# A change to a kernel

A Trainium2 kernel in raw Bass. Each change is traced through the code before it is run; then its result is given, and at the end why.

## The inputs

From the reference program:

~~~python
kernel_name = 'mk_cond_resid_d2_seqx_r4_1a746b'
_drawn_inputs = setup_inputs
def setup_inputs(seed: int=0):
    np.random.seed(seed)
    _w = jnp.asarray
    def _rec_inputs():
        import jax
        import jax.numpy as jnp
        _rk = jax.random.key(seed)
        x = -7.109e-05 + 0.9999 * jax.random.normal(jax.random.fold_in(_rk, 1), (32, 64, 512), jnp.float32)
        _lenS = 64 - jax.random.randint(jax.random.fold_in(_rk, 7), (32,), 0, max(1, 64 // 4) + 1, jnp.int32)
        _lenS2 = 64 - jax.random.randint(jax.random.fold_in(_rk, 8), (32,), 0, max(1, 64 // 4) + 1, jnp.int32)
        itok_B_1_198 = jax.random.randint(jax.random.fold_in(_rk, 11), (32,), 1, 199, jnp.int32)
        itok_B_0_6 = jax.random.randint(jax.random.fold_in(_rk, 12), (32,), 0, 7, jnp.int32)
        return (x, itok_B_1_198, itok_B_0_6)
    x, itok_B_1_198, itok_B_0_6 = _rec_inputs()
    def _L0_cond_setup():
        import jax, jax.numpy as jnp
        import numpy as np
        B, C, T = (128, 64, 512)
        S, D = (200, 64)
        key = jax.random.key(seed)
        k1, k2, k3 = jax.random.split(key, 3)
        x = jax.random.normal(k1, (B, C, T), dtype=jnp.float32)
        conditions = jax.random.randint(k2, (B,), 0, S, dtype=jnp.int64)
        weights = jax.random.normal(k3, (S, C, D), dtype=jnp.float32) / jnp.sqrt(jnp.float32(C))
        return {'x': x, 'conditions': conditions, 'weights': weights}
    _L0_cond_all = _L0_cond_setup()
    _L0_cond_in = {k: v for k, v in _L0_cond_all.items() if k in ('weights',)}
    del _L0_cond_all
    def _L1_cond_setup():
        import jax, jax.numpy as jnp
        import numpy as np
        B, T, D_IN, D_OUT = (16, 512, 512, 512)
        N_ADAPTERS, RANK = (8, 16)
        key = jax.random.key(seed)
        k_x, k_w, k_a, k_b, k_s, k_idx = jax.random.split(key, 6)
        x = jax.random.normal(k_x, (B, T, D_IN), dtype=jnp.float32)
        W = jax.random.normal(k_w, (D_OUT, D_IN), dtype=jnp.float32) * (1.0 / np.sqrt(D_IN))
        A = jax.random.normal(k_a, (N_ADAPTERS, RANK, D_IN), dtype=jnp.float32) * 0.02
        Bm = jax.random.normal(k_b, (N_ADAPTERS, D_OUT, RANK), dtype=jnp.float32) * 0.02
        scalings = jnp.ones((N_ADAPTERS,), dtype=jnp.float32)
        adapter_idx = jax.random.randint(k_idx, (B,), 0, N_ADAPTERS, dtype=jnp.int32)
        return {'x': x, 'W': W, 'A': A, 'Bm': Bm, 'scalings': scalings, 'adapter_idx': adapter_idx}
    _L1_cond_all = _L1_cond_setup()
    _L1_cond_in = {k: v for k, v in _L1_cond_all.items() if k in ('W', 'A', 'Bm', 'scalings')}
    del _L1_cond_all
    return {'x': x, 'itok_B_1_198': itok_B_1_198, 'itok_B_0_6': itok_B_0_6, 'L0_cond_weights': _L0_cond_in['weights'], 'L1_cond_W': _L1_cond_in['W'], 'L1_cond_A': _L1_cond_in['A'], 'L1_cond_Bm': _L1_cond_in['Bm'], 'L1_cond_scalings': _L1_cond_in['scalings']}
def setup_inputs(seed=0):
    import zlib
    import numpy as np
    out = dict(_drawn_inputs(seed))
    spreads = {'L1_cond_scalings': (1.0, 0.2)}
    factors = {}
    for name, (base, spread) in spreads.items():
        noise = np.random.default_rng([zlib.crc32(name.encode()), seed]).standard_normal(out[name].shape)
        drawn = base * np.exp(spread * noise) if base else spread * noise
        out[name] = jnp.asarray(drawn.astype(out[name].dtype))
    for name, factor in factors.items():
        out[name] = (out[name] * factor).astype(out[name].dtype)
    return out
~~~

## The kernel

This version passes the check below.

~~~python
from contextlib import ExitStack
import concourse.bass as bass
from concourse import mybir
def adapted_residual_kernel(nc, x, indices, w0, w_t, a_t, b_t, scalings, b_parts, out):
    fp32 = mybir.dt.float32
    fp32r = mybir.dt.float32r
    int32 = mybir.dt.int32
    ALU = mybir.AluOpType
    ACT = mybir.ActivationFunctionType
    ds = bass.ds
    SAMPLES, C, T = x.shape
    P = 128
    PER = P // C
    TILES = SAMPLES // PER
    PAIRS = TILES // 2
    K = T // P
    ADAPTERS, RANK, OUT = b_t.shape
    AC = PER * RANK
    ROW = AC + OUT + AC
    HALF = (OUT + AC) // 2
    GROUPS = 4
    BANK = 512
    TURN = 6
    WARM_UP = 18
    FIRST = (AC, 0)
    OUT0 = (HALF, HALF - AC)
    SKIP0 = (0, AC)
    LOW_RANK_AT = ((1, HALF - AC), (0, 0))
    ctx = ExitStack()
    with ctx:
        def sb(name, shape, dt):
            return ctx.enter_context(nc.sbuf_tensor(name, shape, dt))
        def ps(name, shape):
            return ctx.enter_context(nc.psum_tensor(name, shape, fp32))
        def sem(name):
            return ctx.enter_context(nc.semaphore(name))
        index_sb = sb("index_sb", [1, 2, SAMPLES], int32)
        x_sb = sb("x_sb", [P, 2, T], fp32)
        w0_sb = sb("w0_sb", [P, 2, P], fp32)
        ident = sb("ident", [P, P], fp32)
        w_raw = sb("w_raw", [P, K, OUT], fp32)
        moving = sb("moving", [P, 2, K, ROW], fp32r)
        a_raw = sb("a_raw", [P, ADAPTERS, K * RANK], fp32)
        a_table = sb("a_table", [P, ADAPTERS, 2, K * RANK], fp32r)
        b_first = sb("b_first", [P, 2, OUT], fp32)
        b_first_high = sb("b_first_high", [P, 2, OUT], fp32r)
        scales = sb("scales", [P, ADAPTERS], fp32)
        scale_first = sb("scale_first", [P, 2], fp32)
        scale_low = sb("scale_low", [P, 2], fp32)
        scale_sb = sb("scale_sb", [P, 1], fp32)
        b_raw = sb("b_raw", [P, OUT], fp32)
        b_split = sb("b_split", [P, 2, OUT], fp32r)
        b_table = sb("b_table", [C, ADAPTERS, OUT], fp32)
        b_stack = sb("b_stack", [P, 2, OUT], fp32r)
        y_high = sb("y_high", [P, 2, K * P], fp32r)
        y_low = sb("y_low", [P, 2, K * P], fp32r)
        warm = sb("warm", [1, 2], fp32)
        mask = sb("mask", [P, AC], fp32)
        low_rows = sb("low_rows", [P, 1], fp32)
        low_rank = sb("low_rank", [P, AC], fp32)
        low_rank_split = sb("low_rank_split", [P, P], fp32r)
        low_rank_t = sb("low_rank_t", [P, 2, P], fp32r)
        out_sb = sb("out_sb", [P, TILES, OUT], fp32)
        y_ps = [ps(f"y_ps{i}", [P, K * P]) for i in range(2)]
        acc_ps = [[ps(f"acc_ps{i}_{j}", [P, BANK]) for j in range(2)] for i in range(2)]
        turn_ps = ps("turn_ps", [P, P])
        start_ps = ps("start_ps", [P, K // 2 * P])
        index_loaded = sem("index_loaded")
        first_x_loaded = sem("first_x_loaded")
        tile_loaded = [sem("even_tile_loaded"), sem("odd_tile_loaded")]
        w_loaded = [sem(f"w_loaded{j}") for j in range(2)]
        a_loaded = sem("a_loaded")
        b_loaded = sem("b_loaded")
        w0_cleared = sem("w0_cleared")
        ident_step = sem("ident_step")
        ident_ready = sem("ident_ready")
        warm_ready = sem("warm_ready")
        mask_ready = sem("mask_ready")
        split_cleared = sem("split_cleared")
        w_diag = sem("w_diag")
        w_high_ready = sem("w_high_ready")
        w_low_ready = sem("w_low_ready")
        a_high_ready = sem("a_high_ready")
        a_ready = sem("a_ready")
        b_high_ready = sem("b_high_ready")
        b_low_ready = sem("b_low_ready")
        b_part_stored = [sem("b_high_stored"), sem("b_low_stored")]
        b_table_loaded = sem("b_table_loaded")
        scales_loaded = sem("scales_loaded")
        b_first_loaded = [sem("b_first_loaded0"), sem("b_first_loaded1")]
        low_rows_ready = sem("low_rows_ready")
        scale_first_ready = sem("scale_first_ready")
        b_first_high_ready = sem("b_first_high_ready")
        w0_ready = sem("w0_ready")
        a_cols_ready = sem("a_cols_ready")
        b_stack_ready = sem("b_stack_ready")
        last_bank0_done = sem("last_bank0_done")
        y_done = sem("y_done")
        y_half_done = sem("y_half_done")
        y_high_ready = sem("y_high_ready")
        y_half_high_ready = sem("y_half_high_ready")
        y_half_low_ready = sem("y_half_low_ready")
        y_low_ready = sem("y_low_ready")
        main_done = sem("main_done")
        low_rank_done = sem("low_rank_done")
        masked = sem("masked")
        split_high = sem("split_high")
        split_ready = sem("split_ready")
        turned = sem("turned")
        low_rank_ready = sem("low_rank_ready")
        acc_done = sem("acc_done")
        out0_ready = sem("out0_ready")
        out1_ready = sem("out1_ready")
        stored = sem("stored")
        LOADED = 16 * (1 + PER)
        block = ctx.enter_context(nc.Block())
        def read_indices(eng, kind, t, count, tiles=1):
            _, values = nc.values_load_multi_w_load_instructions(
                index_sb[0:1, kind, ds(PER * t, PER * tiles)], engines=(eng.engine,), min_val=0, max_val=count - 1)
            return values
        def load_x(eng, t, odd):
            eng.dma_start(x_sb[:, odd, :], x[ds(PER * t, PER), :, :].rearrange("s c l -> (s c) l"),
                          ).then_inc(tile_loaded[odd], 16)
        @block.sync
        def _(sync):
            sync.dma_start(index_sb[:], indices.rearrange("(a i) n -> a i n", a=1)).then_inc(index_loaded, 16)
            def w0_of(t, tiles=1):
                return read_indices(sync, 0, t, w0.shape[0], tiles)
            def load_w0(which, odd):
                for s in range(PER):
                    sync.dma_start(w0_sb[s * C:(s + 1) * C, odd, s * C:(s + 1) * C],
                                   w0[ds(which[s], 1), :, :].rearrange("a c d -> (a c) d"),
                                   ).then_inc(tile_loaded[odd], 16)
            sync.wait_ge(index_loaded, 16)
            sync.wait_ge(w0_cleared, 1)
            load_w0(w0_of(0), 0)
            sync.dma_start(x_sb[:, 0, :], x[0:PER].rearrange("s c l -> (s c) l")).then_inc(first_x_loaded, 16)
            load_w0(w0_of(1), 1)
            sync.dma_start(b_raw[:], b_t.rearrange("a r n -> (a r) n")).then_inc(b_loaded, 16)
            which = w0_of(2)
            sync.wait_ge(y_done, 1)
            load_x(sync, 2, 0)
            load_w0(which, 0)
            which = w0_of(3)
            sync.wait_ge(y_done, 2)
            load_x(sync, 3, 1)
            load_w0(which, 1)
            def load_table(part):
                sync.wait_ge(b_part_stored[part], 16)
                for g in (2 * part, 2 * part + 1):
                    sync.dma_start(b_table[g * RANK:(g + 1) * RANK, :, :], b_parts[part].rearrange("a r n -> r a n"),
                                   ).then_inc(b_table_loaded, 16)
            load_table(0)
            sync.wait_ge(y_done, 3)
            load_x(sync, 4, 0)
            which = w0_of(4)
            load_table(1)
            load_w0(which, 0)
            sync.wait_ge(y_done, 4)
            load_x(sync, 5, 1)
            load_w0(w0_of(5), 1)
            with sync.Fori(3, PAIRS) as n:
                for odd in range(2):
                    sync.wait_ge(y_done, 2 * n + odd - 1)
                    load_x(sync, 2 * n + odd, odd)
                    load_w0(w0_of(2 * n + odd), odd)
            last, odd = TILES - 1, 1
            sync.wait_ge(out1_ready, TILES)
            sync.dma_start(out[PER * last:, :, OUT0[odd]:].rearrange("s c l -> (s c) l"),
                           out_sb[:, last, OUT0[odd]:]).then_inc(stored, 16)
        @block.gpsimd
        def _(pool):
            nc.gpsimd.memset(ident[:], 0.0).then_inc(ident_step, 1)
            nc.gpsimd.memset(w0_sb[:], 0.0).then_inc(w0_cleared, 1)
            pool.wait_ge(ident_step, 1)
            nc.gpsimd.affine_select(out=ident[:], in_=ident[:], compare_op=ALU.not_equal, fill=1.0,
                                    base=0, pattern=[[-1, P]], channel_multiplier=1).then_inc(ident_ready, 1)
            pool.wait_ge(ident_ready, 1)
            def add_identity(turn, odd):
                pool.wait_ge(tile_loaded[odd], LOADED * (turn + 1) - (0 if odd else 16))
                nc.gpsimd.tensor_tensor(out=w0_sb[:, odd, :], in0=w0_sb[:, odd, :], in1=ident[:],
                                        op=ALU.add).then_inc(w0_ready, 1)
            def adapters_of(t):
                return read_indices(pool, 1, t, ADAPTERS)
            def take_a(which, t, odd, first=False):
                at = 0 if odd else AC + OUT
                if not first:
                    pool.wait_ge(main_done, t - 1)
                for s in range(PER):
                    dst = moving[:, :, :, at + s * RANK:at + (s + 1) * RANK].rearrange("p h k r -> p (h k) r")
                    src = a_table[:, ds(which[s], 1), :, :].rearrange("p a h (k r) -> p (a h k) r", k=K)
                    nc.gpsimd.tensor_copy(dst, src.bitcast(fp32)).then_inc(a_cols_ready, 1)
            def first_scales():
                pool.wait_ge(scales_loaded, 16)
                pool.wait_ge(a_cols_ready, 2)
                for t in range(2):
                    for s in range(PER):
                        nc.gpsimd.tensor_copy(scale_first[s * C:(s + 1) * C, t:t + 1],
                                              scales[s * C:(s + 1) * C, ds(first[t][s], 1)],
                                              ).then_inc(scale_first_ready, 1)
                pool.wait_ge(scale_first_ready, 2 * PER)
                pool.wait_ge(low_rows_ready, 1 + PER)
                nc.gpsimd.tensor_tensor(out=scale_low[:], in0=scale_first[:], in1=low_rows[:].to_broadcast([P, 2]),
                                        op=ALU.mult).then_inc(scale_first_ready, 1)
            pool.wait_ge(index_loaded, 16)
            first = read_indices(pool, 1, 0, ADAPTERS, 2)
            first = [first[0:PER], first[PER:]]
            def load_first_b(t, s):
                pool.dma_start(b_first[s * C:(s + 1) * C, t, :],
                               b_t[ds(first[t][s], 1), :, :].to_broadcast([GROUPS, RANK, OUT]),
                               ).then_inc(b_first_loaded[t], 16)
            pool.wait_ge(w_loaded[0], 16)
            load_first_b(0, 0)
            load_first_b(0, 1)
            add_identity(0, 0)
            pool.wait_ge(a_ready, 1)
            take_a(first[0], 0, 0, first=True)
            load_first_b(1, 0)
            first_scales()
            add_identity(0, 1)
            load_first_b(1, 1)
            take_a(first[1], 1, 1, first=True)
            with pool.Fori(1, PAIRS) as n:
                add_identity(n, 0)
                take_a(adapters_of(2 * n), 2 * n, 0)
                add_identity(n, 1)
                take_a(adapters_of(2 * n + 1), 2 * n + 1, 1)
        @block.scalar
        def _(act):
            def load_w(j):
                act.dma_start(w_raw[:, 2 * j:2 * j + 2, :],
                              w_t[2 * j * P:2 * (j + 1) * P, :].rearrange("(k p) n -> p k n", p=P),
                              ).then_inc(w_loaded[j], 16)
            load_w(0)
            act.dma_start(a_raw[:], a_t).then_inc(a_loaded, 16)
            load_w(1)
            act.wait_ge(warm_ready, 1)
            nc.scalar.activation(warm[0:1, 1:2], warm[0:1, 0:1], ACT.Copy)
            def high_of_y(t, odd):
                act.wait_ge(y_done, t + 1)
                nc.scalar.activation(y_high[:, odd, :], y_ps[odd][:], ACT.Copy).then_inc(y_high_ready, 1)
            def copy_bank0(t, odd):
                act.wait_ge(acc_done, t + 1)
                nc.scalar.activation(
                    out_sb[:, ds(t, 1), 0:OUT0[odd]].rearrange("p a n -> p (a n)"),
                    acc_ps[odd][0][:, SKIP0[odd]:SKIP0[odd] + OUT0[odd]], ACT.Copy).then_inc(out0_ready, 1)
            def store(t):
                act.wait_ge(out1_ready, t + 1)
                act.wait_ge(out0_ready, t + 1)
                act.dma_start(out[ds(PER * t, PER), :, :].rearrange("(a s) c l -> (s c) a l", a=1),
                              out_sb[:, ds(t, 1), :]).then_inc(stored, 16)
            for k in range(K):
                act.wait_ge(w_diag, k + 1)
                nc.scalar.activation(moving[:, 0, k, AC:AC + OUT], w_raw[:, k, :], ACT.Copy).then_inc(w_high_ready, 1)
                if k == 1:
                    load_x(act, 1, 1)
                    act.dma_start(scales[:], scalings.rearrange("(a n) -> a n", a=1).to_broadcast([P, ADAPTERS]),
                                  ).then_inc(scales_loaded, 16)
                    act.dma_start(scale_sb[:], scalings.rearrange("(a n) -> a n", n=1).to_broadcast([ADAPTERS, RANK]),
                                  ).then_inc(b_loaded, 16)
            act.wait_ge(y_half_done, 1)
            nc.scalar.activation(y_high[:, 0, 0:K // 2 * P], start_ps[:],
                                 ACT.Copy).then_inc(y_half_high_ready, 1)
            act.wait_ge(y_done, 1)
            nc.scalar.activation(y_high[:, 0, K // 2 * P:], y_ps[0][:, K // 2 * P:],
                                 ACT.Copy).then_inc(y_high_ready, 1)
            def high_of_b(t):
                act.wait_ge(b_first_loaded[t], 16 * PER)
                nc.scalar.activation(b_first_high[:, t, :], b_first[:, t, :], ACT.Copy,
                                     scale=scale_low[:, t:t + 1]).then_inc(b_first_high_ready, 1)
            def store_b(part):
                act.dma_start(b_parts[part].rearrange("a r n -> (a r) n"),
                              b_split[:, part, :].bitcast(fp32)).then_inc(b_part_stored[part], 16)
            act.wait_ge(scale_first_ready, 2 * PER + 1)
            high_of_b(0)
            act.wait_ge(b_loaded, 16 * 2)
            nc.scalar.activation(b_split[:, 0, :], b_raw[:], ACT.Copy, scale=scale_sb[:, 0:1]).then_inc(b_high_ready, 1)
            act.wait_ge(b_high_ready, 1)
            store_b(0)
            high_of_y(1, 1)
            act.wait_ge(b_low_ready, 1)
            store_b(1)
            high_of_b(1)
            high_of_y(2, 0)
            copy_bank0(0, 0)
            high_of_y(3, 1)
            copy_bank0(1, 1)
            with act.Fori(1, PAIRS - 1) as n:
                high_of_y(2 * n + 2, 0)
                store(2 * n - 2)
                copy_bank0(2 * n, 0)
                high_of_y(2 * n + 3, 1)
                store(2 * n - 1)
                copy_bank0(2 * n + 1, 1)
            store(TILES - 4)
            store(TILES - 3)
            copy_bank0(TILES - 2, 0)
            store(TILES - 2)
            last, odd = TILES - 1, 1
            act.wait_ge(last_bank0_done, 1)
            nc.scalar.activation(out_sb[:, last, 0:OUT0[odd]],
                                 acc_ps[odd][0][:, SKIP0[odd]:SKIP0[odd] + OUT0[odd]],
                                 ACT.Copy).then_inc(out0_ready, 1)
            act.wait_ge(out0_ready, TILES)
            act.dma_start(out[PER * last:, :, 0:OUT0[odd]].rearrange("s c l -> (s c) l"),
                          out_sb[:, last, 0:OUT0[odd]]).then_inc(stored, 16)
            act.wait_ge(stored, 16 * (TILES + 1))
        @block.vector
        def _(dve):
            nc.vector.memset(warm[:], 0.0).then_inc(warm_ready, 1)
            nc.vector.memset(mask[:], 0.0).then_inc(mask_ready, 1)
            nc.vector.memset(low_rank_split[:].bitcast(fp32), 0.0).then_inc(split_cleared, 1)
            nc.vector.memset(low_rows[:], 0.0).then_inc(low_rows_ready, 1)
            dve.wait_ge(mask_ready, 1)
            for s in range(PER):
                nc.vector.memset(mask[s * C:(s + 1) * C, s * RANK:(s + 1) * RANK], 1.0).then_inc(mask_ready, 1)
            dve.wait_ge(low_rows_ready, 1)
            for s in range(PER):
                nc.vector.memset(low_rows[s * C + C // 2:(s + 1) * C, :], 1.0).then_inc(low_rows_ready, 1)
            def low_of_y(t, odd):
                dve.wait_ge(y_high_ready, t + 1)
                nc.vector.tensor_tensor(out=y_low[:, odd, :], in0=y_ps[odd][:],
                                        in1=y_high[:, odd, :].bitcast(fp32),
                                        op=ALU.subtract).then_inc(y_low_ready, 1)
            def low_rank_part(t, odd):
                bank, at = LOW_RANK_AT[odd]
                dve.wait_ge(low_rank_done, t + 1)
                nc.vector.tensor_tensor(out=low_rank[:], in0=acc_ps[odd][bank][:, at:at + AC], in1=mask[:],
                                        op=ALU.mult).then_inc(masked, 1)
                parts = low_rank_split[:].rearrange("p (s b h r) -> p h s b r", s=PER, b=2, h=2)
                whole = low_rank[:].rearrange("p (s b r) -> p s b r", s=PER, b=1).to_broadcast([P, PER, 2, RANK])
                dve.wait_ge(masked, t + 1)
                nc.vector.tensor_copy(parts[:, 0], whole).then_inc(split_high, 1)
                dve.wait_ge(split_high, t + 1)
                nc.vector.tensor_tensor(out=parts[:, 1], in0=whole, in1=parts[:, 0].bitcast(fp32),
                                        op=ALU.subtract).then_inc(split_ready, 1)
            def take_turned(t, odd):
                dve.wait_ge(turned, t + 1)
                nc.vector.tensor_copy(low_rank_t[:, odd, :], turn_ps[:]).then_inc(low_rank_ready, 1)
            def copy_bank1(t, odd):
                dve.wait_ge(acc_done, t + 1)
                nc.vector.tensor_copy(out_sb[:, ds(t, 1), OUT0[odd]:OUT].rearrange("p a n -> p (a n)"),
                                      acc_ps[odd][1][:, 0:OUT - OUT0[odd]]).then_inc(out1_ready, 1)
            def adapters_of(t):
                return read_indices(dve, 1, t, ADAPTERS)
            def take_b(which, odd):
                for s in range(PER):
                    nc.vector.tensor_copy(b_stack[s * C:(s + 1) * C, odd, :],
                                          b_table[:, ds(which[s], 1), :].rearrange("p a n -> p (a n)"),
                                          ).then_inc(b_stack_ready, 1)
            def make_b(t):
                dve.wait_ge(scale_first_ready, 2 * PER)
                dve.wait_ge(b_first_high_ready, t + 1)
                nc.vector.scalar_tensor_tensor(out=b_stack[:, t, :], in0=b_first[:, t, :],
                                               scalar=scale_first[:, t:t + 1],
                                               in1=b_first_high[:, t, :].bitcast(fp32),
                                               op0=ALU.mult, op1=ALU.subtract).then_inc(b_stack_ready, PER)
            def low_of_w(k):
                dve.wait_ge(w_high_ready, k + 1)
                nc.vector.tensor_tensor(out=moving[:, 1, k, AC:AC + OUT], in0=w_raw[:, k, :],
                                        in1=moving[:, 0, k, AC:AC + OUT].bitcast(fp32),
                                        op=ALU.subtract).then_inc(w_low_ready, 1)
            def add_diagonal(k):
                dve.wait_ge(w_loaded[k // 2], 16)
                diag = w_raw[:, k, k * P:(k + 1) * P]
                nc.vector.tensor_tensor(out=diag, in0=diag, in1=ident[:], op=ALU.add).then_inc(w_diag, 1)
            dve.wait_ge(ident_ready, 1)
            dve.wait_ge(index_loaded, 16)
            first = [adapters_of(0), adapters_of(1)]
            add_diagonal(0)
            add_diagonal(1)
            dve.wait_ge(a_loaded, 16)
            nc.vector.tensor_copy(a_table[:, :, 0, :], a_raw[:]).then_inc(a_high_ready, 1)
            dve.wait_ge(a_high_ready, 1)
            nc.vector.tensor_tensor(out=a_table[:, :, 1, :], in0=a_raw[:],
                                    in1=a_table[:, :, 0, :].bitcast(fp32),
                                    op=ALU.subtract).then_inc(a_ready, 1)
            low_of_w(0)
            add_diagonal(2)
            add_diagonal(3)
            low_of_w(1)
            low_of_w(2)
            low_of_w(3)
            dve.wait_ge(y_half_high_ready, 1)
            nc.vector.tensor_tensor(out=y_low[:, 0, 0:K // 2 * P], in0=start_ps[:],
                                    in1=y_high[:, 0, 0:K // 2 * P].bitcast(fp32),
                                    op=ALU.subtract).then_inc(y_half_low_ready, 1)
            dve.wait_ge(y_high_ready, 1)
            nc.vector.tensor_tensor(out=y_low[:, 0, K // 2 * P:], in0=y_ps[0][:, K // 2 * P:],
                                    in1=y_high[:, 0, K // 2 * P:].bitcast(fp32),
                                    op=ALU.subtract).then_inc(y_low_ready, 1)
            dve.wait_ge(mask_ready, 1 + PER)
            dve.wait_ge(split_cleared, 1)
            make_b(0)
            low_rank_part(0, 0)
            dve.wait_ge(b_high_ready, 1)
            nc.vector.scalar_tensor_tensor(out=b_split[:, 1, :], in0=b_raw[:], scalar=scale_sb[:, 0:1],
                                           in1=b_split[:, 0, :].bitcast(fp32),
                                           op0=ALU.mult, op1=ALU.subtract).then_inc(b_low_ready, 1)
            low_of_y(1, 1)
            take_turned(0, 0)
            first.append(adapters_of(2))
            copy_bank1(0, 0)
            low_of_y(2, 0)
            low_rank_part(1, 1)
            make_b(1)
            take_turned(1, 1)
            first.append(adapters_of(3))
            copy_bank1(1, 1)
            low_of_y(3, 1)
            low_rank_part(2, 0)
            dve.wait_ge(b_table_loaded, 16 * GROUPS)
            take_b(first[2], 0)
            take_turned(2, 0)
            which = adapters_of(4)
            copy_bank1(2, 0)
            low_of_y(4, 0)
            take_b(first[3], 1)
            low_rank_part(3, 1)
            take_b(which, 0)
            take_turned(3, 1)
            which = adapters_of(5)
            copy_bank1(3, 1)
            low_of_y(5, 1)
            take_b(which, 1)
            def tile(t, odd):
                low_rank_part(t, odd)
                take_turned(t, odd)
                which = adapters_of(t + 2)
                copy_bank1(t, odd)
                low_of_y(t + 2, odd)
                take_b(which, odd)
            with dve.Fori(2, PAIRS - 1) as n:
                tile(2 * n, 0)
                tile(2 * n + 1, 1)
            low_rank_part(TILES - 2, 0)
            take_turned(TILES - 2, 0)
            low_rank_part(TILES - 1, 1)
            copy_bank1(TILES - 2, 0)
            take_turned(TILES - 1, 1)
            copy_bank1(TILES - 1, 1)
        @block.tensor
        def _(pe):
            def layer0(t, odd, halves=False):
                pe.wait_ge(w0_ready, t + 1)
                for k in range(K):
                    y_bank = start_ps if halves and k < K // 2 else y_ps[odd]
                    last = nc.tensor.matmul(y_bank[:, k * P:(k + 1) * P],
                                            x_sb[:, odd, k * P:(k + 1) * P], w0_sb[:, odd, :],
                                            start=True, stop=True)
                    if halves and k == K // 2 - 1:
                        last.then_inc(y_half_done, 1)
                last.then_inc(y_done, 1)
            def main_bank(t, odd, bank, started, between={}):
                at = FIRST[odd] + bank * HALF
                for n, (y, part) in enumerate(((y_high, 0), (y_high, 1), (y_low, 0))):
                    if n == 2:
                        if not started and t == 0:
                            pe.wait_ge(y_half_low_ready, 1)
                        pe.wait_ge(y_low_ready, t + 1)
                    for k in range(K):
                        if not started and t == 0 and n == 0 and k == K // 2:
                            pe.wait_ge(y_high_ready, 1)
                        if not started and t == 0 and n < 2:
                            pe.wait_ge((w_high_ready, w_low_ready)[n], k + 1)
                        if (n, k) in between:
                            between[n, k]()
                        ins = nc.tensor.matmul(acc_ps[odd][bank][:, 0:HALF], y[:, odd, k * P:(k + 1) * P],
                                               moving[:, part, k, at:at + HALF],
                                               start=(n == 0 and k == 0), stop=(n == 2 and k == K - 1))
                return ins
            def delta_bank0(t, odd):
                pe.wait_ge(low_rank_ready, t + 1)
                pe.wait_ge(b_stack_ready, PER * (t + 1))
                return nc.tensor.matmul(acc_ps[odd][0][:, SKIP0[odd]:SKIP0[odd] + OUT0[odd]],
                                        low_rank_t[:, odd, :], b_stack[:, odd, 0:OUT0[odd]],
                                        start=False, stop=True, skip_group_check=True)
            def delta_bank1(t, odd):
                nc.tensor.matmul(acc_ps[odd][1][:, 0:OUT - OUT0[odd]], low_rank_t[:, odd, :],
                                 b_stack[:, odd, OUT0[odd]:OUT], start=False, stop=True,
                                 skip_group_check=True).then_inc(acc_done, 1)
            def delta(t, odd):
                delta_bank0(t, odd)
                delta_bank1(t, odd)
            def layer1(t, odd, started=True, between={}):
                if not started and t == 0:
                    pe.wait_ge(y_half_high_ready, 1)
                else:
                    pe.wait_ge(y_high_ready, t + 1)
                pe.wait_ge(a_cols_ready, PER * (t + 1))
                if started:
                    pe.wait_ge(out0_ready, t - 1)
                    pe.wait_ge(out1_ready, t - 1)
                with_a = LOW_RANK_AT[odd][0]
                main_bank(t, odd, with_a, started).then_inc(low_rank_done, 1)
                main_bank(t, odd, 1 - with_a, True, between).then_inc(main_done, 1)
            def turn(t):
                pe.wait_ge(split_ready, t + 1)
                nc.tensor.transpose(turn_ps[:], low_rank_split[:].bitcast(fp32), ident[:]).then_inc(turned, 1)
            def tile(t, odd):
                layer1(t, odd)
                turn(t)
                layer0(t + 2, odd)
                delta(t, odd)
            pe.wait_ge(ident_ready, 1)
            for _ in range(WARM_UP):
                nc.tensor.matmul(start_ps[:, 0:P], ident[:], ident[:], start=True, stop=True)
            pe.wait_ge(first_x_loaded, 16)
            layer0(0, 0, halves=True)
            layer1(0, 0, started=False, between={(0, 0): lambda: layer0(1, 1)})
            turn(0)
            layer0(2, 0)
            delta(0, 0)
            layer1(1, 1, started=False)
            turn(1)
            layer0(3, 1)
            delta(1, 1)
            with pe.Fori(2, TILES - 2, TURN) as first:
                for j in range(TURN):
                    tile(first + j, j % 2)
            last = TILES - 1
            layer1(last - 1, 0)
            turn(last - 1)
            layer1(last, 1, between={
                (0, 0): lambda: delta(last - 1, 0),
                (1, 2): lambda: turn(last)})
            delta_bank0(last, 1).then_inc(last_bank0_done, 1)
            delta_bank1(last, 1)
def kernel(x, itok_B_1_198, itok_B_0_6, L0_cond_weights, L1_cond_W, L1_cond_A, L1_cond_Bm, L1_cond_scalings):
    import numpy as np
    import concourse.bacc as bacc
    from concourse import mybir as mb
    from concourse.bass_utils import run_bass_kernel_spmd
    n_adapters, rank, d_in = L1_cond_A.shape
    P = 128
    K = d_in // P
    arrays = {
        "x": np.asarray(x),
        "indices": np.stack([np.asarray(itok_B_1_198), np.asarray(itok_B_0_6)]),
        "w0": np.asarray(L0_cond_weights),
        "w_t": np.asarray(L1_cond_W).T,
        "a_t": np.asarray(L1_cond_A).reshape(n_adapters, rank, K, P).transpose(3, 0, 2, 1).reshape(P, n_adapters, K * rank),
        "b_t": np.asarray(L1_cond_Bm).transpose(0, 2, 1),
        "scalings": np.asarray(L1_cond_scalings),
    }
    arrays = {name: np.ascontiguousarray(a) for name, a in arrays.items()}
    nc = bacc.Bacc("TRN2", target_bir_lowering=False, num_devices=1)
    args = [nc.dram_tensor(name, a.shape, mb.dt.from_np(a.dtype), kind="ExternalInput").ap()
            for name, a in arrays.items()]
    args.append(nc.dram_tensor("b_parts", (2,) + arrays["b_t"].shape, mb.dt.float32, kind="Internal").ap())
    args.append(nc.dram_tensor("out", arrays["x"].shape, mb.dt.float32, kind="ExternalOutput").ap())
    adapted_residual_kernel(nc, *args)
    result = run_bass_kernel_spmd(nc, [arrays], core_ids=[0])
    return result.results[0]["out"]
~~~

## The check

Each version is built for the chip and then run in the instruction-level simulator with its race detector on. The run must end, and the outputs must be finite and agree with the reference within bounds. A version can fail by a data race, a semaphore race, a deadlock, NaN or inf, wrong values, a read of memory that it has not written, or a refusal by the build. The simulator fills memory that was never written with NaN and refuses most reads of bytes that still belong to an earlier tile. The race detector takes semaphore waits and drains, with what follows from them, as order. Queue order serves between TensorE's matmuls and transposes, except in the row-tile case below; on another engine it does not order a compute instruction's write after an earlier compute instruction's read, whatever the distance. It also counts as data races, when nothing orders them, two engines on one PSUM bank and 32-partition quadrant, reads included; two matmuls from different row tiles of one tiling mode into one bank and quadrant; and two Pool instructions in which different Q7 cores both read or both write the same 16 partitions, the cores being counted from each operand's start partition. A wait on an engine's compute instruction covers its earlier compute instructions. Most reads of SBUF or PSUM bytes last written under another tensor's name are refused, padding included.

## Change 1, to the kernel above

~~~diff
--- before.py
+++ after.py
@@ -18,6 +18,7 @@
     AC = PER * RANK
     ROW = AC + OUT + AC
     HALF = (OUT + AC) // 2
+    BLOCK = 32
     GROUPS = 4
     BANK = 512
     TURN = 6
@@ -55,15 +56,14 @@
         y_high = sb("y_high", [P, 2, K * P], fp32r)
         y_low = sb("y_low", [P, 2, K * P], fp32r)
         warm = sb("warm", [1, 2], fp32)
-        mask = sb("mask", [P, AC], fp32)
         low_rows = sb("low_rows", [P, 1], fp32)
-        low_rank = sb("low_rank", [P, AC], fp32)
-        low_rank_split = sb("low_rank_split", [P, P], fp32r)
+        odd_rows = sb("odd_rows", [P, 1], fp32)
+        low_rank = sb("low_rank", [P, P], fp32)
+        low_rank_high = sb("low_rank_high", [P, P], fp32r)
         low_rank_t = sb("low_rank_t", [P, 2, P], fp32r)
         out_sb = sb("out_sb", [P, TILES, OUT], fp32)
         y_ps = [ps(f"y_ps{i}", [P, K * P]) for i in range(2)]
         acc_ps = [[ps(f"acc_ps{i}_{j}", [P, BANK]) for j in range(2)] for i in range(2)]
-        turn_ps = ps("turn_ps", [P, P])
         start_ps = ps("start_ps", [P, K // 2 * P])
         index_loaded = sem("index_loaded")
         first_x_loaded = sem("first_x_loaded")
@@ -75,8 +75,9 @@
         ident_step = sem("ident_step")
         ident_ready = sem("ident_ready")
         warm_ready = sem("warm_ready")
-        mask_ready = sem("mask_ready")
-        split_cleared = sem("split_cleared")
+        turned_cleared = sem("turned_cleared")
+        odd_rows_ready = sem("odd_rows_ready")
+        turned = sem("turned")
         w_diag = sem("w_diag")
         w_high_ready = sem("w_high_ready")
         w_low_ready = sem("w_low_ready")
@@ -103,10 +104,7 @@
         y_low_ready = sem("y_low_ready")
         main_done = sem("main_done")
         low_rank_done = sem("low_rank_done")
-        masked = sem("masked")
         split_high = sem("split_high")
-        split_ready = sem("split_ready")
-        turned = sem("turned")
         low_rank_ready = sem("low_rank_ready")
         acc_done = sem("acc_done")
         out0_ready = sem("out0_ready")
@@ -308,12 +306,8 @@
         @block.vector
         def _(dve):
             nc.vector.memset(warm[:], 0.0).then_inc(warm_ready, 1)
-            nc.vector.memset(mask[:], 0.0).then_inc(mask_ready, 1)
-            nc.vector.memset(low_rank_split[:].bitcast(fp32), 0.0).then_inc(split_cleared, 1)
+            nc.vector.memset(low_rank[:], 0.0).then_inc(turned_cleared, 1)
             nc.vector.memset(low_rows[:], 0.0).then_inc(low_rows_ready, 1)
-            dve.wait_ge(mask_ready, 1)
-            for s in range(PER):
-                nc.vector.memset(mask[s * C:(s + 1) * C, s * RANK:(s + 1) * RANK], 1.0).then_inc(mask_ready, 1)
             dve.wait_ge(low_rows_ready, 1)
             for s in range(PER):
                 nc.vector.memset(low_rows[s * C + C // 2:(s + 1) * C, :], 1.0).then_inc(low_rows_ready, 1)
@@ -322,21 +316,25 @@
                 nc.vector.tensor_tensor(out=y_low[:, odd, :], in0=y_ps[odd][:],
                                         in1=y_high[:, odd, :].bitcast(fp32),
                                         op=ALU.subtract).then_inc(y_low_ready, 1)
-            def low_rank_part(t, odd):
+            def low_rank_part(t, odd, meanwhile=None):
                 bank, at = LOW_RANK_AT[odd]
                 dve.wait_ge(low_rank_done, t + 1)
-                nc.vector.tensor_tensor(out=low_rank[:], in0=acc_ps[odd][bank][:, at:at + AC], in1=mask[:],
-                                        op=ALU.mult).then_inc(masked, 1)
-                parts = low_rank_split[:].rearrange("p (s b h r) -> p h s b r", s=PER, b=2, h=2)
-                whole = low_rank[:].rearrange("p (s b r) -> p s b r", s=PER, b=1).to_broadcast([P, PER, 2, RANK])
-                dve.wait_ge(masked, t + 1)
-                nc.vector.tensor_copy(parts[:, 0], whole).then_inc(split_high, 1)
+                for rows in range(P // BLOCK):
+                    s = rows * BLOCK // C
+                    own = acc_ps[odd][bank][rows * BLOCK:(rows + 1) * BLOCK, at + s * RANK:at + (s + 1) * RANK]
+                    twice = own.rearrange("p (h r) -> p h r", h=1).to_broadcast([BLOCK, 2, RANK])
+                    for pair in range(2):
+                        to = s * C + pair * BLOCK
+                        block = low_rank[to:to + BLOCK, rows * BLOCK:(rows + 1) * BLOCK]
+                        nc.vector.transpose(block.rearrange("p (h r) -> p h r", h=2), twice).then_inc(turned, 1)
+                which = meanwhile and meanwhile()
+                dve.wait_ge(turned, 2 * (P // BLOCK) * (t + 1))
+                nc.vector.tensor_scalar(low_rank_high[:], low_rank[:], odd_rows[:, 0:1], None,
+                                        ALU.mult).then_inc(split_high, 1)
                 dve.wait_ge(split_high, t + 1)
-                nc.vector.tensor_tensor(out=parts[:, 1], in0=whole, in1=parts[:, 0].bitcast(fp32),
-                                        op=ALU.subtract).then_inc(split_ready, 1)
-            def take_turned(t, odd):
-                dve.wait_ge(turned, t + 1)
-                nc.vector.tensor_copy(low_rank_t[:, odd, :], turn_ps[:]).then_inc(low_rank_ready, 1)
+                nc.vector.tensor_tensor(out=low_rank_t[:, odd, :], in0=low_rank[:], in1=low_rank_high[:].bitcast(fp32),
+                                        op=ALU.subtract).then_inc(low_rank_ready, 1)
+                return which
             def copy_bank1(t, odd):
                 dve.wait_ge(acc_done, t + 1)
                 nc.vector.tensor_copy(out_sb[:, ds(t, 1), OUT0[odd]:OUT].rearrange("p a n -> p (a n)"),
@@ -367,6 +365,8 @@
             dve.wait_ge(ident_ready, 1)
             dve.wait_ge(index_loaded, 16)
             first = [adapters_of(0), adapters_of(1)]
+            nc.vector.tensor_reduce(odd_rows[:], ident[:].rearrange("p (q h r) -> p h q r", h=2, r=RANK)[:, 1],
+                                    mybir.AxisListType.XY, ALU.add).then_inc(odd_rows_ready, 1)
             add_diagonal(0)
             add_diagonal(1)
             dve.wait_ge(a_loaded, 16)
@@ -389,8 +389,8 @@
             nc.vector.tensor_tensor(out=y_low[:, 0, K // 2 * P:], in0=y_ps[0][:, K // 2 * P:],
                                     in1=y_high[:, 0, K // 2 * P:].bitcast(fp32),
                                     op=ALU.subtract).then_inc(y_low_ready, 1)
-            dve.wait_ge(mask_ready, 1 + PER)
-            dve.wait_ge(split_cleared, 1)
+            dve.wait_ge(turned_cleared, 1)
+            dve.wait_ge(odd_rows_ready, 1)
             make_b(0)
             low_rank_part(0, 0)
             dve.wait_ge(b_high_ready, 1)
@@ -398,35 +398,29 @@
                                            in1=b_split[:, 0, :].bitcast(fp32),
                                            op0=ALU.mult, op1=ALU.subtract).then_inc(b_low_ready, 1)
             low_of_y(1, 1)
-            take_turned(0, 0)
             first.append(adapters_of(2))
             copy_bank1(0, 0)
             low_of_y(2, 0)
             low_rank_part(1, 1)
             make_b(1)
-            take_turned(1, 1)
             first.append(adapters_of(3))
             copy_bank1(1, 1)
             low_of_y(3, 1)
             low_rank_part(2, 0)
             dve.wait_ge(b_table_loaded, 16 * GROUPS)
             take_b(first[2], 0)
-            take_turned(2, 0)
             which = adapters_of(4)
             copy_bank1(2, 0)
             low_of_y(4, 0)
             take_b(first[3], 1)
             low_rank_part(3, 1)
             take_b(which, 0)
-            take_turned(3, 1)
             which = adapters_of(5)
             copy_bank1(3, 1)
             low_of_y(5, 1)
             take_b(which, 1)
             def tile(t, odd):
-                low_rank_part(t, odd)
-                take_turned(t, odd)
-                which = adapters_of(t + 2)
+                which = low_rank_part(t, odd, lambda: adapters_of(t + 2))
                 copy_bank1(t, odd)
                 low_of_y(t + 2, odd)
                 take_b(which, odd)
@@ -434,10 +428,9 @@
                 tile(2 * n, 0)
                 tile(2 * n + 1, 1)
             low_rank_part(TILES - 2, 0)
-            take_turned(TILES - 2, 0)
+            dve.wait_ge(low_rank_ready, TILES - 1)
             low_rank_part(TILES - 1, 1)
             copy_bank1(TILES - 2, 0)
-            take_turned(TILES - 1, 1)
             copy_bank1(TILES - 1, 1)
         @block.tensor
         def _(pe):
@@ -494,12 +487,8 @@
                 with_a = LOW_RANK_AT[odd][0]
                 main_bank(t, odd, with_a, started).then_inc(low_rank_done, 1)
                 main_bank(t, odd, 1 - with_a, True, between).then_inc(main_done, 1)
-            def turn(t):
-                pe.wait_ge(split_ready, t + 1)
-                nc.tensor.transpose(turn_ps[:], low_rank_split[:].bitcast(fp32), ident[:]).then_inc(turned, 1)
             def tile(t, odd):
                 layer1(t, odd)
-                turn(t)
                 layer0(t + 2, odd)
                 delta(t, odd)
             pe.wait_ge(ident_ready, 1)
@@ -508,11 +497,9 @@
             pe.wait_ge(first_x_loaded, 16)
             layer0(0, 0, halves=True)
             layer1(0, 0, started=False, between={(0, 0): lambda: layer0(1, 1)})
-            turn(0)
             layer0(2, 0)
             delta(0, 0)
             layer1(1, 1, started=False)
-            turn(1)
             layer0(3, 1)
             delta(1, 1)
             with pe.Fori(2, TILES - 2, TURN) as first:
@@ -520,10 +507,8 @@
                     tile(first + j, j % 2)
             last = TILES - 1
             layer1(last - 1, 0)
-            turn(last - 1)
             layer1(last, 1, between={
-                (0, 0): lambda: delta(last - 1, 0),
-                (1, 2): lambda: turn(last)})
+                (1, 0): lambda: delta(last - 1, 0)})
             delta_bank0(last, 1).then_inc(last_bank0_done, 1)
             delta_bank1(last, 1)
 def kernel(x, itok_B_1_198, itok_B_0_6, L0_cond_weights, L1_cond_W, L1_cond_A, L1_cond_Bm, L1_cond_scalings):
~~~

### Trace

1. The diff, in order. Constants: BLOCK = 32. Buffers: mask goes, odd_rows [128,1] arrives, low_rank grows to [128,128], low_rank_high (fp32r) replaces low_rank_split, and turn_ps goes. Semaphores: mask_ready, split_cleared, masked and split_ready go; turned_cleared and odd_rows_ready arrive; turned passes from TensorE to VectorE. VectorE prologue: memset of low_rank. low_rank_part: 8 transposes from PSUM, then a multiply and a subtract into low_rank_t. A tensor_reduce makes odd_rows. All take_turned calls go, and one wait on low_rank_ready is added in the tail. TensorE: all turn calls go, and the last delta(last - 1, 0) moves from (0, 0) to (1, 0).

2. Sizes: SAMPLES 32, PER 2, TILES 16, PAIRS 8, K 4, AC 32, ROW 576, HALF 272, OUT0 (272, 240), LOW_RANK_AT ((1,240),(0,0)).

3. Does the transpose put the data where delta expects it? For rows = 0..3, s = 0,0,1,1. `own` is partitions 32·rows..+32 and the 16 columns at at + 16s, seen twice as [32,2,16]. The output for pair 0 or 1 is low_rank[64s + 32·pair ..+32, 32·rows ..+32]. Row 64s+32·pair+16h+r, column i, thus holds own[i, r]. For rows = 2, the outputs are partitions 64..95 and 96..127 at columns 64..95. The old layout "(s b h r)", once transposed, has the same row index. The blocks of the wrong sample are never written after the memset and stay 0, which does the work of the mask.

4. Does high/low splitting survive? odd_rows sums ident over columns q·32+16+r, so it is 1 exactly where p mod 32 ≥ 16 (h = 1). low_rank_high is then 0 for h = 0 and the fp32r rounding for h = 1. The subtract gives round(low_rank) for h = 0 and whole minus high for h = 1. That is the old parts[:,0] and parts[:,1]. b_stack is high in groups 0 and 1 and low in groups 2 and 3, each 16 rows, so the four products match as before.

5. Operand legality. VectorE may read PSUM and write SBUF; the output is fp32 in SBUF, and every start is 0, 32, 64 or 96. The Trainium skill says the VectorE transpose works in 32×32 blocks, and each call here is one 32×32 block. The source has a zero step in a free dim, which is an element step; partitions still come from dim 0. Both sides have shape [32,2,16]. The skill does not say whether a three-dim pattern is accepted by the builder for this instruction, so some risk stays. Each transpose has one input, so the two-SBUF-inputs hang condition does not arise. The local name `block` in low_rank_part does not disturb the outer `@block.tensor`.

6. First reads. odd_rows: tensor_reduce comes after `dve.wait_ge(ident_ready, 1)`, and `dve.wait_ge(odd_rows_ready, 1)` precedes its use. low_rank: memset, then `dve.wait_ge(turned_cleared, 1)` before low_rank_part(0, 0), so both the overwrite and the zeros read are ordered. low_rank_high is fully written before `split_high`.

7. Within tile t: 8 increments per tile, waited as 2·4·(t+1): 8 at t = 0, 64 at t = 7, 128 at t = 15. All come from VectorE, and tile t+1 cannot begin its transposes before the wait of tile t. split_high is waited at t+1. The read-after-write pairs are closed.

8. Can the transposes of t+1 overwrite low_rank while tile t's subtract reads it? Queue order is no help on VectorE. In the loop, the wait low_rank_done ≥ t+2 is met by layer1(t+1), which TensorE issues after delta(t), which waited `low_rank_ready, t + 1`, set by that subtract. The multiply read precedes it and is covered. For t = 0, delta(0, 0) precedes layer1(1, 1). For t = 13, delta(13) ends the last loop trip before layer1(14).

9. The tail differs: layer1(15)'s first bank now finishes before delta(14), since `between` applies to the second bank only. low_rank_done = 16 therefore says nothing about tile 14's subtract. The added `dve.wait_ge(low_rank_ready, TILES - 1)` asks for 15, which is tiles 0..14. This is the line that orders low_rank there.

10. low_rank_t[:, odd] at tile t against delta(t-2)'s read: low_rank_done ≥ t+1 follows layer1(t), which TensorE runs after delta(t-2). At t = 15, delta(13) is in the loop; at t = 14, delta(12) is too. A wait on a matmul covers the earlier ones.

11. PSUM banks. In the loop, while VectorE transposes out of acc_ps[odd][with_a], TensorE fills acc_ps[odd][1 - with_a] and y_ps[odd], other banks. delta(t) writes the with_a bank only after low_rank_ready ≥ t+1, after all 8 transposes. ScalarE reads acc_ps[odd][0] only after acc_done, or last_bank0_done for tile 15. A new layer1 on the pair of banks waits `out0_ready, t - 1` and `out1_ready, t - 1`. Separate banks, or ordered accesses, throughout.

12. Waits removed with turn and take_turned: split_ready on TensorE and turned on VectorE. Did anything else lean on them? y_ps[odd] is rewritten by layer0(t+2) after layer1(t), whose `y_low_ready, t + 1` covers the readers. b_stack[odd] for t+2 is rewritten after copy_bank1(t), which waits acc_done ≥ t+1: take_b(first[2], 0) follows copy_bank1(0), take_b(first[3], 1) follows copy_bank1(1), and take_b for 4 and 5 follow copy_bank1(2) and (3). mask_ready had no other reader.

13. Deadlock? Tile 0: low_rank_part(0) needs low_rank_done 1, and delta(0) needs low_rank_ready 1 and b_stack_ready 2 from make_b(0). Tile 1: make_b(1) needs b_first_high_ready 2, after store_b(1), itself after b_low_ready, which precedes low_of_y(1, 1). Middle tile 8: low_rank_part(8) frees delta(8), then copy_bank1(8) proceeds. Tail: delta(14) needs 15, given before VectorE asks for low_rank_done 16; delta_bank0(15) needs 16. copy_bank1(14) waits acc_done 15 from delta(14). Key (1, 0) is visited, so delta(14) is issued once. No cycle appears.

14. Space: one PSUM tensor leaves, and SBUF grows by a few hundred bytes. The tensor_reduce and tensor_scalar operands are fp32, with an fp32 pointer scalar.

15. Weighing: no fault follows from the printed lines. The riskiest new access is the rewriting of low_rank by tile 15's transposes, closed by `dve.wait_ge(low_rank_ready, TILES - 1)`. The remaining doubt is the builder's handling of a broadcast three-dim transpose source. The version is forecast to pass.

Verdict before the run: it passes the check (chance of passing: 83 in 100).

### Result

The version passed the check.

## Why change 1 passed

A near version failed with a data race:

~~~text
RaceCondition: Single-core race (core 0)
WRITE(low_rank) without proper synchronization with prior op READ(low_rank) which is DVE instruction #228, but this WRITE is only synchronized with DVE instructions through #227.
Prior Instruction I-1160 : DVE TensorTensor wait:S[split_high]>=15 out=[dt.float32r@low_rank_t_set:[[256, 128], [1, 128]]] in=[dt.float32@low_rank_set:[[128, 128], [1, 128]], dt.float32@low_rank_high_set:[[128, 128], [1, 128]]] op=AluOpType.subtract  update:S[low_rank_ready]++1
[cut]
~~~

From that version to this one:

~~~diff
--- before.py
+++ after.py
@@ -429,4 +429,5 @@
                 tile(2 * n + 1, 1)
             low_rank_part(TILES - 2, 0)
+            dve.wait_ge(low_rank_ready, TILES - 1)
             low_rank_part(TILES - 1, 1)
             copy_bank1(TILES - 2, 0)
~~~

VectorE reuses the single `low_rank` buffer each tile, so the transposes of tile t+1 must follow the subtract of tile t that reads it. The check's rule decides: outside TensorE, queue order does not order a compute instruction's write after an earlier compute instruction's read.

In the loop the order comes through TensorE. `delta(t)` waits `low_rank_ready, t + 1` and precedes `layer1(t + 1)`, whose `low_rank_done` the next transposes await. In the tail this chain breaks: `delta(last - 1, 0)` sits in `between`, passed only to the second `main_bank` call, while `low_rank_done` 16 is raised at the end of the first. `dve.wait_ge(low_rank_ready, TILES - 1)`, a wait for 15, closes the gap.

The near version lacks only that line. Its message names the prior read: I-1160, the subtract waiting `split_high` >= 15, hence tile 14. The writer is not named; likely it is a tile 15 transpose. Order reaches only #227, likely the multiply, which the `split_high` wait covers.

In the starting kernel the old delta also came late, but `take_turned(TILES - 2, 0)` waited `turned` 15, which TensorE raised only after `split_ready` 15, before VectorE began tile 15.

The trace in hindsight. The forecast was right. Steps 8 and 9 decided it: the loop's order runs through `delta`, the tail's only through the added wait. Step 9 holds, but "now finishes before delta(14)" is not an effect of the change: with the old key (0, 0) it already did, since `between` went to the second bank then too. Step 14 is false in "tensor_reduce and tensor_scalar operands are fp32": the output of `tensor_scalar`, `low_rank_high`, is fp32r. Step 5's open doubt, the broadcast transpose source from PSUM, is settled for the build and the simulator; no chip run is shown.

To carry over. When a change removes a round trip through another engine from a loop with a single scratch buffer, check the peeled last tiles separately: the wait that orders the buffer's reuse in the loop may be met before the needed read there.
